# A change to a kernel

A Trainium2 kernel in raw Bass. Each change is traced through the code before it is run; then its result is given, and at the end why.

## The inputs

The reference program's inputs, by name, type and shape:

~~~text
x: float32 [64, 256, 257, 2]
L0_tok_sqrt_eig: float32 [1, 256, 257]
L0_tok_pct: float32 [257, 256, 256]
L0_attn_K: float32 [512, 512]
L0_attn_temperature: float32 [1]
L0_attn_bias: float32 [1]
L0_ffn_W: float32 [7, 160, 160]
L0_ffn_b: float32 [7, 160]
~~~

## The kernel

This version passes the check below. Parts that the changes do not touch are left out, as marked.

~~~python
from contextlib import ExitStack
import numpy as np
import concourse.bass as bass
from concourse import mybir
F32 = mybir.dt.float32
F32R = mybir.dt.float32r
U32 = mybir.dt.uint32
ACT = mybir.ActivationFunctionType
ALU = mybir.AluOpType
AX_X = mybir.AxisListType.X
P = 128
NB, NLAT, MMAX, NLON = 64, 256, 257, 512
TILES = NLAT // P
CH = NLON // P
# ... lines 15 to 18 left out
ROW = 40
OUT_LO, OUT_W = 128, 32
FAR = 1048576.0
HALF = NLON // 2
MID = 5
WCOLS = 3 * P + 224
TJ = 8
MAGIC = 12582912.0
def wait(eng, sem, value):
# ... lines 28 to 34 stand in the diff
        def sem(name):
            return ctx.enter_context(nc.semaphore(name))
        xg = sb("xg", [P, RING1, GM * 2, P])
        pg = sb("pg", [P, RING1, GM * 2, NLAT])
# ... lines 39 to 45 stand in the diff
        scaled = sem("s1_scaled")
# ... lines 47 to 52 stand in the diff
        @block.sync
        def _(sp):
            def load(g, b):
                sp.dma_start(xg[:, b], xs_in[:, bass.ds(g * GM * 2, GM * 2), :]).then_inc(loaded[b], 16)
                sp.dma_start(pg[:, b], pct_in[:, bass.ds(g * GM * 2, GM * 2), :]).then_inc(loaded[b], 16)
# ... lines 58 to 63 stand in the diff
                    load(g0 + b, b)
            sp.wait_ge(summed, GROUPS - RING1 + 1)
            sp.dma_start(xg[:, 0, 0:2], xs_in[:, GROUPS * GM * 2:, :]).then_inc(loaded[0], 16)
            sp.dma_start(pg[:, 0, 0:2], pct_in[:, GROUPS * GM * 2:, :]).then_inc(loaded[0], 16)
        @block.vector
        def _(dve):
            def scale(g, b):
                wait(dve, summed, g - 1)
                nc.vector.tensor_tensor(
                    cg[:, b % 2], xg[:, b], se_view(g), ALU.mult).then_inc(scaled, 1)
# ... lines 74 to 85 stand in the diff
                    scale(g0 + b, b)
            dve.wait_ge(loaded[0], 32 * (GROUPS // RING1 + 1))
            dve.wait_ge(summed, GROUPS - 1)
            nc.vector.tensor_tensor(
                cg[:, 0, 0:2], xg[:, 0, 0:2],
                se[:, GROUPS * GM * 2:].unsqueeze(2).to_broadcast([P, 2, P]), ALU.mult).then_inc(scaled, 1)
# ... lines 92 to 114 left out
        def _(act):
            def copy_out(g, b):
# ... lines 117 to 121 left out
                for j in range(4):
                    nc.scalar.copy(stage[:, b % 2, 2 * j:2 * j + 2, :],
                                   bank[(b % 2) * 4 + j][:, :, :]).then_inc(copied, 1)
                act.wait_ge(copied, g * 4 + 4)
                for c in range(2):
                    act.dma_start(spec[:, bass.ds(g * GM + c * NLAT, GM), :],
# ... lines 128 to 133 stand in the diff
            act.wait_ge(summed, GROUPS + 1)
            act.wait_ge(stored[0], 32 * (GROUPS // 2))
            nc.scalar.copy(stage[:, 0, 0, :], bank[0][:, 0, :]).then_inc(copied, 1)
            act.wait_ge(copied, GROUPS * 4 + 1)
            act.dma_start(spec[:, NLAT, :], stage[0:NB, 0, 0, :]).then_inc(stored[0], 16)
            act.wait_ge(stored[0], 32 * (GROUPS // 2) + 16)
            act.wait_ge(stored[1], 32 * (GROUPS // 2))
# ... lines 141 to 168 stand in the diff
        h = sb("h", [P, 4, TILES, NLON])
        xn = sb("xn", [P, 2, TILES, NLON])
        xnhi = sb("xnhi", [P, 4, TILES, NLON], F32R)
        xnlo = sb("xnlo", [P, 4, TILES, NLON], F32R)
        xThi = sb("xThi", [P, 2, CH, NLAT], F32R)
# ... lines 174 to 202 left out
        acc3 = sb("acc3", [P, 2, 3])
        pos = sb("pos", [P, 2, 3])
# ... lines 205 to 219 stand in the diff
        pe_dft = sem("pe_dft")
        pe_xT = sem("pe_xT")
# ... lines 222 to 225 left out
        pe_rank = sem("pe_rank")
# ... lines 227 to 230 left out
        act_tanh = sem("act_tanh")
# ... lines 232 to 234 left out
        act_pos = sem("act_pos")
# ... lines 236 to 259 left out
        pool_idx = sem("pool_idx")
        pool_rec = sem("pool_rec")
# ... lines 262 to 268 stand in the diff
            eng.nop(nofuse=True)
        def slots(eng, slot):
            for i in range(FIRST, LOOP[0]):
                slot(i, i % 4, lambda n: 0 <= n < NB)
            with eng.Fori(LOOP[0], LOOP[1] - 3, 4) as i0:
                for u in range(4):
                    slot(i0 + u, (LOOP[0] + u) % 4, lambda n: True)
            for i in range(LOOP[1], LAST + 1):
# ... lines 277 to 287 stand in the diff
            for n in range(4):
                load(n, n)
            def slot(i, k, has):
                if has(i + 6):
                    sp.wait_ge(pe_dft, (i + 2) * 2 + 2)
                    load(i + 6, (k + 2) % 4)
                if has(i - 2):
                    sp.wait_ge(act_out, (i - 2) * 2 + 2)
# ... lines 296 to 307 left out
        def _(pe):
# ... lines 309 to 332 left out
            def inverse_dft(n, k):
                pe.wait_ge(x_loaded[k], n * 4 + (16 - 4 * k))
                for t in range(TILES):
                    wait(pe, dve_h, (n - 1) * 4 + 2 * t + 2)
                    for q in range(2):
                        for c in range(2):
                            last = nc.tensor.matmul(ps_dft[t][:, q * HALF:(q + 1) * HALF],
                                                    xt[:, k, c * 2 + q, t * P:(t + 1) * P],
                                                    dft[:, c * 2 + q, :], start=(c == 0), stop=(c == 1))
                    last.then_inc(pe_dft, 1)
            def attend(n, k):
# ... lines 344 to 347 left out
                for t in range(TILES):
                    wait(pe, dve_h2, (n - 1) * 2 + t + 1)
                    product3(ps_av[t][:, :],
                             [(pThi[:, s, t * P:(t + 1) * P], pTlo[:, s, t * P:(t + 1) * P],
# ... lines 352 to 358 stand in the diff
            def x_T(n, k):
                pe.wait_ge(dve_xn, n * 2 + 2)
                wait(pe, dve_keylo, n * 2)
                wait(pe, act_keyhi, n * 2)
                for t in range(TILES):
                    for d in range(CH):
                        last = nc.tensor.transpose(ps_kx[t][:, d * P:(d + 1) * P],
                                                   xn[:, k % 2, t, d * P:(d + 1) * P], ident[:, :])
                    last.then_inc(pe_xT, 1)
            def logits(i, k):
# ... lines 369 to 375 stand in the diff
                                      xThi[:, k % 2, e, :], xTlo[:, k % 2, e, :]) for e in range(CH)])
                last.then_inc(pe_logit, 1)
# ... lines 378 to 398 stand in the diff
        def _(act):
            def slot(i, k, has):
                if has(i - 1):
                    act.wait_ge(pe_logit, i)
                    wait(act, pool_l, i - 1)
                    nc.scalar.activation(th[:, :, :], ps_l[:, :, :], ACT.Tanh,
                                         bias=bias[:, 0:1]).then_inc(act_tanh, 1)
# ... lines 406 to 408 left out
                    for t in range(TILES):
                        nc.scalar.activation(pr[:, t, :], lg[:, t, :], ACT.Exp, bias=nmx[:, t:t + 1],
                                             accum_out=ssum[:, (k + 1) % 2, t:t + 1]).then_inc(act_exp, 1)
                if has(i):
                    for b in range(2):
                        act.wait_ge(pe_key, i * 2 + b + 1)
# ... lines 415 to 420 stand in the diff
                    nc.scalar.copy(pThi[:, :, :], ps_pT[:, :, :]).then_inc(act_pThi, 1)
                if has(i + 1):
# ... lines 423 to 425 left out
                    nc.scalar.copy(xnhi[:, (k + 1) % 4], xn[:, (k + 1) % 2]).then_inc(act_xnhi, 1)
                if has(i - 2):
# ... lines 428 to 435 left out
                    for t in range(TILES):
                        nc.scalar.activation(o[:, k % 2, t], h2[:, k % 2, t], ACT.Identity,
                                             bias=sh2[:, k % 2, t:t + 1],
                                             scale=sc2[:, k % 2, t:t + 1]).then_inc(act_out, 1)
                if has(i + 2):
                    n = i + 2
                    for t in range(TILES):
# ... lines 443 to 453 stand in the diff
                        act.wait_ge(pe_xT, n * 2 + t + 1)
# ... lines 455 to 462 stand in the diff
            def slot(i, k, has):
                if has(i - 1):
# ... lines 465 to 546 left out
                if has(i + 1):
# ... lines 548 to 550 left out
                    nc.vector.tensor_tensor(xnlo[:, r4], xn[:, r2], xnhi[:, r4].bitcast(F32),
                                            ALU.subtract).then_inc(dve_xnlo, 1)
                    wait(dve, pe_logit, n - 1)
                    for t in range(TILES):
                        dve.wait_ge(act_xThi, n * 2 + t + 1)
                        nc.vector.tensor_tensor(xTlo[:, r2, :, t * P:(t + 1) * P],
                                                ps_kx[t][:, :].rearrange("p (d w) -> p d w", d=CH),
                                                xThi[:, r2, :, t * P:(t + 1) * P].bitcast(F32),
                                                ALU.subtract).then_inc(dve_xTlo, 1)
            nc.vector.memset(ones[:, :], 1.0).then_inc(consts_set, 1)
            nc.vector.memset(mhalf[:, :], -0.5).then_inc(consts_set, 1)
# ... lines 562 to 571 stand in the diff
            def slot(i, k, has):
                if has(i - 1):
                    pool.wait_ge(act_tanh, i)
                    wait(pool, act_exp, (i - 1) * 2)
                    nc.gpsimd.tensor_tensor(lg[:, :, :], th[:, :, :], band[:, :, :], ALU.add).then_inc(pool_l, 1)
                    pool.wait_ge(dve_max, i * 2)
                    settled(pool)
                    nc.gpsimd.tensor_scalar(nmx[:, :], mx[:, :], -1.0, None, ALU.mult).then_inc(pool_nmx, 1)
                if has(i - 2):
# ... lines 581 to 583 left out
                    nc.gpsimd.tensor_scalar(ve[:, 1, :], mv2[:, r2, :, 1], EPS, None, ALU.add).then_inc(pool_ve, 1)
# ... lines 585 to 626 left out
                if has(i - 2):
# ... lines 628 to 635 left out
                    nc.gpsimd.tensor_tensor(acc3[:, r2, 1:2], acc3[:, r2, 0:1], mask3[:, r2, 0:1],
                                            ALU.add).then_inc(pool_mask, 1)
                    pool.wait_ge(pool_mask, n * 4 + 3)
                    nc.gpsimd.tensor_tensor(acc3[:, r2, 2:3], acc3[:, r2, 1:2], mask3[:, r2, 1:2],
                                            ALU.add).then_inc(pool_mask, 1)
                    if not isinstance(n, int) or n + 1 < NB:
                        pool.wait_ge(pool_mask, n * 4 + 4)
                if has(i + 2):
                    n, r4 = i + 2, (k + 2) % 4
                    pool.wait_ge(dve_mv1, n * 2 + 2)
                    settled(pool)
                    nc.gpsimd.tensor_scalar(ve[:, 0, :], mv1[:, r4, :, 1], EPS, None, ALU.add).then_inc(pool_ve, 1)
# ... lines 648 to 678 stand in the diff
        xin = sb("xin", [64, TJ * P], F32R)
# ... lines 680 to 697 stand in the diff
        feat_part = sem("feat_part")
        feat_made = sem("feat_made")
        feat_T = sem("feat_T")
        xin_made = sem("xin_made")
        pe_layer = sem("pe_layer")
        act_relu = sem("act_relu")
# ... lines 704 to 747 stand in the diff
                nc.vector.tensor_copy(oph[:, :], r[:, :, 5]).then_inc(feat_part, 1)
                dve.wait_ge(feat_part, s * 2 + 2)
                f4 = feat[:, :, :].rearrange("p j (q w) -> p j q w", q=2)
                for at in (0, 4):
                    nc.vector.tensor_tensor(f4[:, :, :, at:at + 2], n16[:, :, :].rearrange("p j (b q) -> p j q b", q=2),
                                            v.rearrange("p j (b q) -> p j q b", q=2), ALU.subtract).then_inc(feat_made, 1)
                high = oph[:, :].bitcast(F32).unsqueeze(2).to_broadcast([P, TJ, 2])
                for at in (2, 6):
# ... lines 756 to 776 stand in the diff
                nc.vector.tensor_scalar(res[:, 2], res[:, 1], -MAGIC, 0.0, ALU.add, ALU.max).then_inc(dve_res, 1)
# ... lines 778 to 784 stand in the diff
                for q in range(2):
                    nc.vector.scalar_tensor_tensor(out=oc[:, :, q * 16:(q + 1) * 16], in0=hot[:, q * TJ:(q + 1) * TJ],
# ... lines 787 to 871 stand in the diff
                    nc.gpsimd.indirect_dma_start(
                        out=out_rows, out_offset=bass.IndirectOffsetOnAxis(ap=dest[:, j:j + 1], axis=0),
                        in_=oc[:, j, :], in_offset=None, bounds_check=NB * NLAT * (NLON // OUT_W) - 1,
# ... lines 875 to 890 stand in the diff
    dft = np.zeros((P, 4, HALF))
    for q in range(2):
        m = 2 * p + q
        angle = 2 * np.pi * np.mod(m * j, NLON) / NLON
        dft[:, q] = np.where(m == 0, 1.0, 2.0) * np.cos(angle)
        dft[:, 2 + q] = -2.0 * np.sin(angle)
    dft[0, 2] = np.cos(np.pi * j[0])
# ... lines 898 to 900 left out
    band = np.where(inside, 0.0, -10000.0).reshape(TILES, P, NLAT).transpose(1, 0, 2)
    w16 = np.tile(16.0 - np.arange(16), 4)[None, :].repeat(P, 0)
    row = (np.arange(TILES)[None, :] * P + np.arange(P)[:, None]) * 16.0 + OUT_LO // OUT_W
    tri = (np.arange(P)[:, None] < np.arange(P)[None, :])
    sel = np.zeros((64, 2))
    for at in (0, 32):
        sel[at:at + 4, 0] = 1.0
        sel[at + 4:at + 7, 1] = 1.0
    iota = np.arange(16)[None, :].repeat(P, 0)
    f = lambda a: np.ascontiguousarray(a, dtype=np.float32)
    return dict(dft=f(dft), band=f(band), w16=f(w16), row=f(row), tri=f(tri), ident=f(np.eye(P)),
                sel=f(sel), iota=f(iota))
def ffn_layout(W, b):
    T = W.transpose(0, 2, 1)
    W1 = np.zeros((64, 6, P), W.dtype)
# ... lines 916 to 920 left out
    Wm = np.zeros((P, MID, WCOLS), W.dtype)
    for w in range(MID):
        t = T[1 + w]
        Wm[:, w, 0:P] = t[0:P, 0:P]
        for g in range(4):
# ... lines 926 to 936 stand in the diff
    return dict(W1=W1, Wm=Wm, W7=W7, fb=fb)
def kernel(**inputs):
# ... lines 939 to 942 left out
    xs = x.reshape(NB, 2, P, MMAX, 2).transpose(2, 3, 1, 4, 0).reshape(P, MMAX * 2, P)
    pct = np.asarray(inputs["L0_tok_pct"]).reshape(MMAX, 2, P, NLAT).transpose(2, 0, 1, 3).reshape(P, MMAX * 2, NLAT)
    se = np.asarray(inputs["L0_tok_sqrt_eig"])[0].reshape(2, P, MMAX).transpose(1, 2, 0).reshape(P, MMAX * 2)
    K = np.asarray(inputs["L0_attn_K"]).reshape(CH, P, NLON).transpose(1, 0, 2)
    arrays = dict(xs=xs, pct=pct, se=se, K=K,
                  temp=np.asarray(inputs["L0_attn_temperature"]).reshape(1, 1),
# ... lines 949 to 959 left out
~~~

## The check

Each version is built for the chip and then run in the instruction-level simulator with its race detector on. The run must end, and the outputs must be finite and agree with the reference within bounds. A version can fail by a data race, a semaphore race, a deadlock, NaN or inf, wrong values, a read of memory that it has not written, or a refusal by the build. The simulator fills memory that was never written with NaN and refuses most reads of bytes that still belong to an earlier tile.

## Change 1, to the kernel above

~~~diff
--- before.py
+++ after.py
@@ -28,7 +28,29 @@
     if isinstance(value, int) and value <= 0:
         return
     eng.wait_ge(sem, value)
-def stage1_spectrum(nc, ctx0, xs_in, pct_in, se_in, spec, recs):
+class OnChip:
+    def __init__(self, nc, ctx):
+        def sb(name, shape, dt=F32):
+            return ctx.enter_context(nc.sbuf_tensor(name, shape, dt))
+        self.dft = sb("dft", [P, 4, HALF])
+        self.Khi = sb("Khi", [P, CH, NLON], F32R)
+        self.Klo = sb("Klo", [P, CH, NLON], F32R)
+        self.band = sb("band", [P, TILES, NLAT])
+        self.w16 = sb("w16", [P, 64])
+        self.tri = sb("tri", [P, P])
+        self.ident = sb("ident", [P, P])
+        self.temp = sb("temp", [P, 1])
+        self.bias = sb("bias", [P, 1])
+        self.rows = sb("rows", [P, TILES])
+        self.Whi = sb("Whi", [P, MID, WCOLS], F32R)
+        self.Wlo = sb("Wlo", [P, MID, WCOLS], F32R)
+        self.W1 = sb("W1", [64, 6, P], F32R)
+        self.W7 = sb("W7", [P, 8, 4])
+        self.fb = sb("fb", [P, 13])
+        self.sel = sb("sel", [64, 2])
+        self.iota = sb("iota", [P, 16])
+        self.count_i = sb("count_i", [P, 1], U32)
+def stage1_spectrum(nc, const, xs_in, pct_in, se_in, K_in, W1_in, Wm_in, others, spec, recs):
     with ExitStack() as ctx:
         def sb(name, shape, dt=F32):
             return ctx.enter_context(nc.sbuf_tensor(name, shape, dt))
@@ -39,7 +61,11 @@
         cg = sb("cg", [P, 2, GM * 2, P])
         se = sb("se", [P, MMAX * 2])
         stage = sb("stage", [P, 2, GM, NLAT])
-        rec0 = sb("rec0", [P, 32, ROW])
+        rec0 = sb("rec0", [P, 8, ROW])
+        Kf = sb("Kf", [P, CH, NLON])
+        Wf = sb("Wf", [P, MID, WCOLS])
+        W1f = sb("W1f", [64, 6, P])
+        W1h = sb("W1h", [64, 6, P], F32R)
         bank = [ctx.enter_context(nc.psum_tensor(f"s1b{i}", [P, 2, NLAT], F32)) for i in range(8)]
         se_loaded = sem("se_loaded")
         loaded = [sem(f"s1_loaded{i}") for i in range(RING1)]
@@ -47,6 +73,9 @@
         summed = sem("s1_summed")
         copied = sem("s1_copied")
         stored = [sem(f"s1_stored{i}") for i in range(2)]
+        const_loaded = sem("const_loaded")
+        const_hi = sem("const_hi")
+        const_lo = sem("const_lo")
         rec_filled = sem("rec_filled")
         rec_stored = sem("rec_stored")
         block = ctx.enter_context(nc.Block())
@@ -58,6 +87,9 @@
             sp.dma_start(se[:, :], se_in).then_inc(se_loaded, 16)
             for b in range(RING1):
                 load(b, b)
+                if b == 1:
+                    for dst, src in ((Kf[:, :, :], K_in), (Wf[:, :, :], Wm_in), (W1f[:, :, :], W1_in), *others):
+                        sp.dma_start(dst, src).then_inc(const_loaded, 16)
             with nc.sync.Fori(RING1, GROUPS - RING1 + 1, RING1) as g0:
                 for b in range(RING1):
                     sp.wait_ge(summed, g0 + (b - RING1 + 1))
@@ -74,12 +106,28 @@
             def se_view(g):
                 v = se[:, bass.ds(g * GM * 2, GM * 2)]
                 return v.unsqueeze(2).to_broadcast([P, GM * 2, P])
+            def split_weights():
+                dve.wait_ge(const_loaded, 16 * (3 + len(others)))
+                dve.wait_ge(const_hi, 3)
+                for lo, full, hi in ((const.Klo, Kf, const.Khi), (const.Wlo, Wf, const.Whi), (W1f, W1f, W1h)):
+                    nc.vector.tensor_tensor(lo[:, :, :], full[:, :, :], hi[:, :, :].bitcast(F32),
+                                            ALU.subtract).then_inc(const_lo, 1)
+                dve.wait_ge(const_lo, 3)
+                nc.vector.tensor_scalar(W1f[:, :, :], W1f[:, :, :], const.sel[:, 1:2], None, ALU.mult).then_inc(const_lo, 1)
+                dve.wait_ge(const_lo, 4)
+                nc.vector.scalar_tensor_tensor(
+                    out=const.W1[:, :, :].rearrange("p a b -> p (a b)"),
+                    in0=W1h[:, :, :].bitcast(F32).rearrange("p a b -> p (a b)"), scalar=const.sel[:, 0:1],
+                    in1=W1f[:, :, :].rearrange("p a b -> p (a b)"), op0=ALU.mult, op1=ALU.add).then_inc(const_lo, 1)
             nc.vector.memset(rec0[:, :, 1:ROW], 0.0).then_inc(rec_filled, 1)
             nc.vector.memset(rec0[:, :, 0:1], FAR).then_inc(rec_filled, 1)
             dve.wait_ge(se_loaded, 16)
             for b in range(RING1):
                 dve.wait_ge(loaded[b], 32)
                 scale(b, b)
+                if b == 1:
+                    split_weights()
+            dve.wait_ge(const_lo, 5)
             with nc.vector.Fori(RING1, GROUPS - RING1 + 1, RING1) as g0:
                 for b in range(RING1):
                     dve.wait_ge(loaded[b], g0 * (32 // RING1) + 32)
@@ -128,6 +176,10 @@
                                   stage[c * NB:(c + 1) * NB, b % 2]).then_inc(stored[b % 2], 16)
             for b in range(RING1):
                 copy_out(b, b)
+                if b == 0:
+                    act.wait_ge(const_loaded, 16 * (3 + len(others)))
+                    for hi, full in ((const.Khi, Kf), (const.Whi, Wf), (W1h, W1f)):
+                        nc.scalar.copy(hi[:, :, :], full[:, :, :]).then_inc(const_hi, 1)
             with nc.scalar.Fori(RING1, GROUPS - RING1 + 1, RING1) as g0:
                 for b in range(RING1):
                     copy_out(g0 + b, b)
@@ -141,28 +193,19 @@
         @block.gpsimd
         def _(pool):
             pool.wait_ge(rec_filled, 2)
-            view = recs.rearrange("(p q r) w -> p q r w", p=P, r=32)
-            for q in range(4):
+            view = recs.rearrange("(p q r) w -> p q r w", p=P, r=8)
+            for q in range(NLAT // 16):
                 pool.dma_start(view[:, q], rec0[:, :, :]).then_inc(rec_stored, 16)
-            pool.wait_ge(rec_stored, 64)
-def stage2_blocks(nc, ctx0, K_in, temp_in, bias_in, dft_in, band_in, weight16_in, row_in, tri_in, ident_in,
-                  spec, recs, out, count_i):
+            pool.wait_ge(rec_stored, NLAT)
+def stage2_blocks(nc, const, spec, recs, out):
     with ExitStack() as ctx:
         def sb(name, shape, dt=F32):
             return ctx.enter_context(nc.sbuf_tensor(name, shape, dt))
         def sem(name):
             return ctx.enter_context(nc.semaphore(name))
-        dft = sb("dft", [P, 4, HALF])
-        Kf = sb("Kf", [P, CH, NLON])
-        Khi = sb("Khi", [P, CH, NLON], F32R)
-        Klo = sb("Klo", [P, CH, NLON], F32R)
-        band = sb("band", [P, TILES, NLAT])
-        w16 = sb("w16", [P, 64])
-        tri = sb("tri", [P, P])
+        dft, Khi, Klo, band, w16 = const.dft, const.Khi, const.Klo, const.band, const.w16
+        tri, ident, temp, bias, rows = const.tri, const.ident, const.temp, const.bias, const.rows
         ones = sb("ones", [P, P])
-        ident = sb("ident", [P, P])
-        temp = sb("temp", [P, 1])
-        bias = sb("bias", [P, 1])
         mhalf = sb("mhalf", [P, TILES])
         xt = sb("xt", [P, 4, 4, NLAT])
         od = sb("od", [P, TILES, HALF])
@@ -205,15 +248,11 @@
         nom = sb("nom", [P, TILES])
         fidx = sb("fidx", [P, TILES])
         idx = sb("idx", [P, 4, TILES], U32)
-        rows = sb("rows", [P, TILES])
         ps_dft = [ctx.enter_context(nc.psum_tensor(f"ps_dft{i}", [P, NLON], F32)) for i in range(2)]
         ps_kx = [ctx.enter_context(nc.psum_tensor(f"ps_kx{i}", [P, NLON], F32)) for i in range(2)]
         ps_av = [ctx.enter_context(nc.psum_tensor(f"ps_av{i}", [P, NLON], F32)) for i in range(2)]
         ps_l = ctx.enter_context(nc.psum_tensor("ps_l", [P, TILES, NLAT], F32))
         ps_pT = ctx.enter_context(nc.psum_tensor("ps_pT", [P, TILES, NLAT], F32))
-        const_loaded = sem("const_loaded")
-        k_hi = sem("k_hi")
-        k_lo = sem("k_lo")
         consts_set = sem("consts_set")
         x_loaded = [sem(f"x_loaded{i}") for i in range(4)]
         out_stored = [sem(f"out_stored{i}") for i in range(2)]
@@ -262,7 +301,6 @@
         rec_sent = [sem(f"rec_sent{i}") for i in range(4)]
         cnt_stored = sem("cnt_stored")
         block = ctx.enter_context(nc.Block())
-        CONSTS = 11
         FIRST, LAST = -2, NB + 2
         LOOP = (7, NB - 5)
         def settled(eng):
@@ -277,11 +315,6 @@
                 slot(i, i % 4, lambda n: 0 <= n < NB)
         @block.sync
         def _(sp):
-            for dst, src in ((dft[:, :, :], dft_in), (Kf[:, :, :], K_in), (band[:, :, :], band_in),
-                             (w16[:, :], weight16_in), (tri[:, :], tri_in), (ident[:, :], ident_in),
-                             (temp[:, :], temp_in.to_broadcast([P, 1])), (bias[:, :], bias_in.to_broadcast([P, 1])),
-                             (rows[:, :], row_in)):
-                sp.dma_start(dst, src).then_inc(const_loaded, 16)
             def load(n, k):
                 sp.dma_start(xt[:, k].rearrange("p (h q) w -> p h (q w)", h=2),
                              spec[n].rearrange("(h p q) w -> p h (q w)", h=2, q=2)).then_inc(x_loaded[k], 16)
@@ -352,7 +385,7 @@
                                xnhi[:, k, s, :], xnlo[:, k, s, :]) for s in range(TILES)]).then_inc(pe_av, 1)
             def rank(n, k):
                 pe.wait_ge(pool_mask, n * 4 + 4)
-                pe.wait_ge(act_tanh, n + 2 if not isinstance(n, int) else min(n + 2, NB))
+                pe.wait_ge(act_tanh, n + 3 if not isinstance(n, int) else min(n + 3, NB))
                 nc.tensor.matmul(ps_l[:, 0, 0:3], tri[:, :], mask3[:, k % 2, :], start=True, stop=False)
                 nc.tensor.matmul(ps_l[:, 0, 0:3], ones[:, :], acc3[:, k % 2, :],
                                  start=False, stop=True).then_inc(pe_rank, 1)
@@ -369,7 +402,7 @@
                 pe.wait_ge(dve_keylo, i * 2 + 2)
                 pe.wait_ge(act_keyhi, i * 2 + 2)
                 wait(pe, act_tanh, i)
-                wait(pe, act_pos, i - 1)
+                wait(pe, act_pos, i - 2)
                 for t in range(TILES):
                     last = product3(ps_l[:, t, :],
                                     [(keyhi[:, e, t * P:(t + 1) * P], keylo[:, e, t * P:(t + 1) * P],
@@ -378,21 +411,18 @@
             def slot(i, k, has):
                 if has(i):
                     keys(i, k)
+                if has(i - 3):
+                    rank(i - 3, (k + 1) % 4)
                 if has(i - 1):
                     probs_T(i - 1)
                 if has(i + 2):
                     inverse_dft(i + 2, (k + 2) % 4)
                 if has(i - 1):
                     attend(i - 1, (k + 3) % 4)
-                if has(i - 2):
-                    rank(i - 2, (k + 2) % 4)
                 if has(i + 1):
                     x_T(i + 1, (k + 1) % 4)
                 if has(i):
                     logits(i, k)
-            pe.wait_ge(const_loaded, 16 * 9)
-            pe.wait_ge(k_hi, 1)
-            pe.wait_ge(k_lo, 1)
             pe.wait_ge(consts_set, 4)
             slots(nc.tensor, slot)
         @block.scalar
@@ -415,6 +445,11 @@
                         wait(act, pe_logit, i)
                         nc.scalar.copy(keyhi[:, 2 * b:2 * b + 2, :].rearrange("p e w -> p (e w)"),
                                        ps_kx[b][:, :]).then_inc(act_keyhi, 1)
+                if has(i - 3):
+                    n = i - 3
+                    act.wait_ge(pe_rank, n + 1)
+                    wait(act, pool_idx, (n - 1) * 3)
+                    nc.scalar.copy(pos[:, (k + 1) % 2, :], ps_l[:, 0, 0:3]).then_inc(act_pos, 1)
                 if has(i - 1):
                     act.wait_ge(pe_pT, i)
                     wait(act, pe_av, (i - 1) * 2)
@@ -443,11 +478,6 @@
                         act.wait_ge(pe_dft, n * 2 + t + 1)
                         wait(act, dve_h, (n - 1) * 4 + 2 * t + 2)
                         nc.scalar.copy(od[:, t, :], ps_dft[t][:, HALF:NLON]).then_inc(act_od, 1)
-                if has(i - 2):
-                    n = i - 2
-                    act.wait_ge(pe_rank, n + 1)
-                    wait(act, pool_idx, (n - 1) * 3)
-                    nc.scalar.copy(pos[:, k % 2, :], ps_l[:, 0, 0:3]).then_inc(act_pos, 1)
                 if has(i + 1):
                     n = i + 1
                     for t in range(TILES):
@@ -455,8 +485,6 @@
                         wait(act, pe_logit, n - 1)
                         nc.scalar.copy(xThi[:, (k + 1) % 2, :, t * P:(t + 1) * P],
                                        ps_kx[t][:, :].rearrange("p (d w) -> p d w", d=CH)).then_inc(act_xThi, 1)
-            act.wait_ge(const_loaded, 16 * 9)
-            nc.scalar.copy(Khi[:, :, :], Kf[:, :, :]).then_inc(k_hi, 1)
             slots(nc.scalar, slot)
         @block.vector
         def _(dve):
@@ -562,10 +590,6 @@
             nc.vector.memset(mask3[:, :, :], 0.0).then_inc(consts_set, 1)
             nc.vector.memset(acc3[:, :, :], 0.0).then_inc(consts_set, 1)
             nc.vector.memset(rec[:, :, :, :], 0.0).then_inc(consts_set, 1)
-            dve.wait_ge(const_loaded, 16 * 9)
-            dve.wait_ge(k_hi, 1)
-            nc.vector.tensor_tensor(Klo[:, :, :], Kf[:, :, :], Khi[:, :, :].bitcast(F32),
-                                    ALU.subtract).then_inc(k_lo, 1)
             slots(nc.vector, slot)
         @block.gpsimd
         def _(pool):
@@ -648,31 +672,19 @@
                     pool.wait_ge(pool_ve, (max(n - 3, 0) if isinstance(n, int) else n - 3) + n + 1)
                     wait(pool, dve_xn, (n - 3) * 2)
                     nc.gpsimd.tensor_tensor(rstd1[:, r4, :], ve[:, 0, :], mhalf[:, :], ALU.pow).then_inc(pool_rstd1, 1)
-            pool.wait_ge(const_loaded, 16 * 9)
             pool.wait_ge(consts_set, 5)
             slots(nc.gpsimd, slot)
             for r in range(4):
                 pool.wait_ge(rec_sent[r], 32 * (NB // 4))
-            nc.gpsimd.tensor_copy(count_i[:, :], pos[:, (NB - 1) % 2, 2:3])
-def stage3_ffn(nc, W1_in, Wm_in, W7_in, bias_in, sel_in, iota_in, ident_in, recs, out, count_i):
+            nc.gpsimd.tensor_copy(const.count_i[:, :], pos[:, (NB - 1) % 2, 2:3])
+def stage3_ffn(nc, const, recs, out):
     with ExitStack() as ctx:
         def sb(name, shape, dt=F32):
             return ctx.enter_context(nc.sbuf_tensor(name, shape, dt))
         def sem(name):
             return ctx.enter_context(nc.semaphore(name))
-        W1f = sb("W1f", [64, 6, P])
-        W1h = sb("W1h", [64, 6, P], F32R)
-        W1l = sb("W1l", [64, 6, P])
-        W1 = sb("W1", [64, 6, P], F32R)
-        Wf = sb("Wf", [P, MID, WCOLS])
-        Whi = sb("Whi", [P, MID, WCOLS], F32R)
-        Wlo = sb("Wlo", [P, MID, WCOLS], F32R)
-        W7 = sb("W7", [P, 5])
-        fb = sb("fb", [P, 13])
-        sel = sb("sel", [64, 2])
-        iota = sb("iota", [P, 16])
-        ident = sb("ident3", [P, P])
-        rt = sb("rt", [P, 1, TJ, ROW])
+        Whi, Wlo, W1, W7, fb, ident = const.Whi, const.Wlo, const.W1, const.W7, const.fb, const.ident
+        rt = sb("rt", [P, 2, TJ, ROW])
         n16 = sb("n16", [P, TJ, 4])
         oph = sb("oph", [P, TJ], F32R)
         feat = sb("feat", [P, TJ, 64])
@@ -680,18 +692,15 @@
         act_f = sb("act_f", [P, 2, 5, 512])
         act_hi = sb("act_hi", [P, 2, 5, 512], F32R)
         act_lo = sb("act_lo", [P, 2, 5, 512], F32R)
+        y4 = sb("y4", [4, 512])
         res = sb("res", [P, 4, 2 * TJ])
         hot = sb("hot", [P, 2 * TJ, 16])
         oc = sb("oc", [P, TJ, OUT_W])
         dest = sb("dest", [P, TJ], U32)
         ps_main = [ctx.enter_context(nc.psum_tensor(f"ps_main{i}", [P, 512], F32)) for i in range(5)]
         ps_x = [ctx.enter_context(nc.psum_tensor(f"ps_x{i}", [P, 512], F32)) for i in range(2)]
-        ps_y = ctx.enter_context(nc.psum_tensor("ps_y", [P, 2 * TJ], F32))
-        w_loaded = sem("w_loaded")
-        w_hi = sem("w_hi")
-        w_lo = sem("w_lo")
-        w1_lo = sem("w1_lo")
-        feat_zero = sem("feat_zero")
+        ps_y = ctx.enter_context(nc.psum_tensor("ps_y", [4, 512], F32))
+        start = sem("ffn_start")
         rec_loaded = sem("rec_loaded")
         rec_used = sem("rec_used")
         oc_free = sem("oc_free")
@@ -704,44 +713,41 @@
         dve_relu = sem("dve_relu")
         dve_relo = sem("dve_relo")
         pe_y = sem("pe_y")
+        act_y = sem("act_y")
+        pe_yT = sem("pe_yT")
         dve_res = sem("dve_res")
         dve_hot = sem("dve_hot")
         scattered = sem("scattered")
         block = ctx.enter_context(nc.Block())
         LAYERS = MID + 1
-        order = (0, 1, 2, 3, 4)
-        def steps(eng, body):
-            count = eng.value_load(count_i[0:1, 0:1], min_val=0, max_val=NB * NLAT)
-            with eng.Fori(0, NB * NLAT // (TJ * P)) as s:
-                with eng.If(count > s * (TJ * P)):
-                    body(s)
+        TOK = TJ * P
+        STEPS = NB * NLAT // TOK
+        def steps(eng, ahead, body):
+            count = eng.value_load(const.count_i[0:1, 0:1], min_val=0, max_val=NB * NLAT)
+            with eng.If(count > 0):
+                ahead()
+            with eng.Fori(0, STEPS, 2) as s0:
+                for u in range(2):
+                    s = s0 + u
+                    with eng.If(count > s * TOK):
+                        body(s, u, lambda: eng.If(count > (s + 1) * TOK))
         @block.sync
         def _(sp):
-            for dst, src in ((W1f[:, :, :], W1_in), (Wf[:, :, :], Wm_in), (W7[:, :], W7_in), (fb[:, :], bias_in),
-                             (sel[:, :], sel_in), (iota[:, :], iota_in), (ident[:, :], ident_in)):
-                sp.dma_start(dst, src).then_inc(w_loaded, 16)
-            def body(s):
-                sp.wait_ge(rec_used, s + 1)
-                sp.dma_start(rt[:, 0], recs[bass.ds(s * (TJ * P), TJ * P), :]
+            def load(s, u):
+                sp.dma_start(rt[:, u], recs[bass.ds(s * TOK, TOK), :]
                              .rearrange("(p j) w -> p j w", p=P)).then_inc(rec_loaded, 16)
-            steps(nc.sync, body)
+            def load_in_range(s, u):
+                load(nc.s_assert_within(s, 0, STEPS - 1), u)
+            def body(s, u, coming):
+                with coming():
+                    sp.wait_ge(rec_used, s + 1)
+                    load_in_range(s + 1, 1 - u)
+            sp.wait_ge(start, 2)
+            steps(nc.sync, lambda: load(0, 0), body)
         @block.vector
         def _(dve):
-            nc.vector.memset(feat[:, :, :], 0.0).then_inc(feat_zero, 1)
-            nc.vector.memset(rt[:, 0], 0.0).then_inc(rec_used, 1)
-            dve.wait_ge(w_loaded, 16 * 7)
-            dve.wait_ge(w_hi, 2)
-            nc.vector.tensor_tensor(Wlo[:, :, :], Wf[:, :, :], Whi[:, :, :].bitcast(F32), ALU.subtract).then_inc(w_lo, 1)
-            nc.vector.tensor_tensor(W1l[:, :, :], W1f[:, :, :], W1h[:, :, :].bitcast(F32), ALU.subtract).then_inc(w1_lo, 1)
-            dve.wait_ge(w1_lo, 1)
-            nc.vector.tensor_scalar(W1l[:, :, :], W1l[:, :, :], sel[:, 1:2], None, ALU.mult).then_inc(w1_lo, 1)
-            dve.wait_ge(w1_lo, 2)
-            nc.vector.scalar_tensor_tensor(
-                out=W1[:, :, :].rearrange("p a b -> p (a b)"), in0=W1h[:, :, :].bitcast(F32).rearrange("p a b -> p (a b)"),
-                scalar=sel[:, 0:1], in1=W1l[:, :, :].rearrange("p a b -> p (a b)"), op0=ALU.mult, op1=ALU.add).then_inc(w_lo, 1)
-            dve.wait_ge(feat_zero, 1)
-            def body(s):
-                r = rt[:, 0]
+            def features(s, u):
+                r = rt[:, u]
                 v = r[:, :, 1:5]
                 dve.wait_ge(rec_loaded, s * 16 + 16)
                 nc.vector.tensor_scalar(n16[:, :, :], v, 0.0, 16.0, ALU.is_gt, ALU.mult).then_inc(feat_part, 1)
@@ -756,21 +762,25 @@
                     nc.vector.tensor_copy(f4[:, :, :, at], high).then_inc(feat_made, 1)
                 nc.vector.tensor_tensor(f4[:, :, :, 3], r[:, :, 5].unsqueeze(2).to_broadcast([P, TJ, 2]), high,
                                         ALU.subtract).then_inc(feat_made, 1)
-                for L in range(LAYERS):
-                    for i, g in enumerate(order):
-                        done = s * (5 * LAYERS) + (5 * L + i + 1)
-                        dve.wait_ge(pe_layer, done)
-                        if L < LAYERS - 1:
-                            dve.wait_ge(act_relu, s * (5 * MID) + (5 * L + i + 1))
-                        col = (L if g < 4 else 6 + L)
-                        nc.vector.tensor_scalar(act_f[:, L % 2, g], ps_main[g][:, :], fb[:, col:col + 1], 0.0,
-                                                ALU.add, ALU.max).then_inc(dve_relu, 1)
-                        if L < LAYERS - 1:
-                            dve.wait_ge(dve_relu, done)
-                            nc.vector.tensor_tensor(act_lo[:, L % 2, g], act_f[:, L % 2, g],
-                                                    act_hi[:, L % 2, g].bitcast(F32), ALU.subtract).then_inc(dve_relo, 1)
-                dve.wait_ge(pe_y, s + 1)
-                nc.vector.tensor_scalar(res[:, 0], ps_y[:, :], fb[:, 12:13], -1.0, ALU.add, ALU.max).then_inc(dve_res, 1)
+            def relu(s, L):
+                for g in range(5):
+                    done = s * (5 * LAYERS) + (5 * L + g + 1)
+                    dve.wait_ge(pe_layer, done)
+                    if L < LAYERS - 1:
+                        dve.wait_ge(act_relu, s * (5 * MID) + (5 * L + g + 1))
+                    col = (L if g < 4 else 6 + L)
+                    nc.vector.tensor_scalar(act_f[:, L % 2, g], ps_main[g][:, :], fb[:, col:col + 1], 0.0,
+                                            ALU.add, ALU.max).then_inc(dve_relu, 1)
+                    if L < LAYERS - 1:
+                        dve.wait_ge(dve_relu, done)
+                        nc.vector.tensor_tensor(act_lo[:, L % 2, g], act_f[:, L % 2, g],
+                                                act_hi[:, L % 2, g].bitcast(F32), ALU.subtract).then_inc(dve_relo, 1)
+            def results(s, u):
+                r = rt[:, u]
+                dve.wait_ge(pe_yT, s + 1)
+                nc.vector.tensor_scalar(res[:, 0].rearrange("p (q a c) -> p q a c", q=2, a=2),
+                                        ps_x[0][:, 0:2 * TJ].rearrange("p (c q a) -> p q a c", q=2, a=2),
+                                        fb[:, 12:13], -1.0, ALU.add, ALU.max).then_inc(dve_res, 1)
                 dve.wait_ge(dve_res, s * 4 + 1)
                 nc.vector.tensor_scalar(res[:, 1], res[:, 0], 16.0, MAGIC, ALU.min, ALU.add).then_inc(dve_res, 1)
                 dve.wait_ge(dve_res, s * 4 + 2)
@@ -778,7 +788,7 @@
                 dve.wait_ge(dve_res, s * 4 + 3)
                 nc.vector.tensor_scalar(res[:, 3], res[:, 2], 15.0, None, ALU.min).then_inc(dve_res, 1)
                 dve.wait_ge(dve_res, s * 4 + 4)
-                nc.vector.tensor_tensor(hot[:, :, :], iota[:, :].unsqueeze(1).to_broadcast([P, 2 * TJ, 16]),
+                nc.vector.tensor_tensor(hot[:, :, :], const.iota[:, :].unsqueeze(1).to_broadcast([P, 2 * TJ, 16]),
                                         res[:, 3].unsqueeze(2).to_broadcast([P, 2 * TJ, 16]), ALU.is_equal).then_inc(dve_hot, 1)
                 dve.wait_ge(dve_hot, s + 1)
                 dve.wait_ge(oc_free, s + 1)
@@ -787,85 +797,119 @@
                                                    scalar=2.0, in1=r[:, :, 8 + q * 16:24 + q * 16],
                                                    op0=ALU.mult, op1=ALU.add)
                 nc.vector.tensor_copy(dest[:, :], r[:, :, 0]).then_inc(rec_used, 1)
-            steps(nc.vector, body)
+            def first():
+                features(0, 0)
+                relu(0, 0)
+            def body(s, u, coming):
+                relu(s, 1)
+                with coming():
+                    features(s + 1, 1 - u)
+                for L in range(2, LAYERS):
+                    relu(s, L)
+                with coming():
+                    relu(s + 1, 0)
+                results(s, u)
+            nc.vector.memset(feat[:, :, :], 0.0).then_inc(start, 1)
+            nc.vector.memset(rt[:, :, :, :], 0.0).then_inc(rec_used, 1)
+            nc.vector.memset(res[:, :, :], 0.0).then_inc(start, 1)
+            dve.wait_ge(start, 2)
+            steps(nc.vector, first, body)
         @block.scalar
         def _(act):
-            act.wait_ge(w_loaded, 16 * 7)
-            nc.scalar.copy(Whi[:, :, :], Wf[:, :, :]).then_inc(w_hi, 1)
-            nc.scalar.copy(W1h[:, :, :], W1f[:, :, :]).then_inc(w_hi, 1)
-            def body(s):
+            def round_in(s):
                 act.wait_ge(feat_T, s + 1)
                 for a in range(2):
                     nc.scalar.copy(xin[:, a * 512:(a + 1) * 512], ps_x[a][0:64, :]).then_inc(xin_made, 1)
-                for L in range(LAYERS - 1):
-                    for i, g in enumerate(order):
-                        act.wait_ge(pe_layer, s * (5 * LAYERS) + (5 * L + i + 1))
-                        col = (L if g < 4 else 6 + L)
-                        nc.scalar.activation(act_hi[:, L % 2, g], ps_main[g][:, :], ACT.Relu,
-                                             bias=fb[:, col:col + 1]).then_inc(act_relu, 1)
-            steps(nc.scalar, body)
+            def relu(s, L):
+                for g in range(5):
+                    act.wait_ge(pe_layer, s * (5 * LAYERS) + (5 * L + g + 1))
+                    col = (L if g < 4 else 6 + L)
+                    nc.scalar.activation(act_hi[:, L % 2, g], ps_main[g][:, :], ACT.Relu,
+                                         bias=fb[:, col:col + 1]).then_inc(act_relu, 1)
+            def first():
+                round_in(0)
+                relu(0, 0)
+            def body(s, u, coming):
+                for L in range(1, LAYERS - 1):
+                    relu(s, L)
+                with coming():
+                    round_in(s + 1)
+                    relu(s + 1, 0)
+                act.wait_ge(pe_y, s + 1)
+                nc.scalar.copy(y4[:, :], ps_y[:, :]).then_inc(act_y, 1)
+            steps(nc.scalar, first, body)
         @block.tensor
         def _(pe):
-            pe.wait_ge(w_loaded, 16 * 7)
-            pe.wait_ge(w_lo, 2)
-            def body(s):
+            def features_T(s):
                 pe.wait_ge(feat_made, s * 5 + 5)
                 pe.nop(nofuse=True)
                 for j in range(TJ):
                     last = nc.tensor.transpose(ps_x[j // 4][0:64, (j % 4) * P:(j % 4 + 1) * P], feat[:, j, :], ident[:, :])
                 last.then_inc(feat_T, 1)
+            def first_layer(s):
                 pe.wait_ge(xin_made, s * 2 + 2)
                 for g in range(4):
+                    wait(pe, dve_relu, s * (5 * LAYERS) - 4 + g)
                     nc.tensor.matmul(ps_main[g][:, :], W1[:, g // 2, :], xin[:, (g % 2) * 512:(g % 2 + 1) * 512],
                                      start=True, stop=True).then_inc(pe_layer, 1)
+                wait(pe, dve_relu, s * (5 * LAYERS))
                 for g in range(4):
                     last = nc.tensor.matmul(ps_main[4][:, :], W1[:, 2 + g, :], xin[:, (g % 2) * 512:(g % 2 + 1) * 512],
                                             start=(g == 0), stop=(g == 3))
                 last.then_inc(pe_layer, 1)
+            def layer(s, L):
+                src = (L - 1) % 2
+                def ready(g):
+                    pe.wait_ge(dve_relo, s * (5 * MID) + (5 * (L - 1) + g + 1))
+                def product(out_ap, lo, hi, cols, g, start, stop):
+                    w = L - 1
+                    nc.tensor.matmul(out_ap, Whi[lo:hi, w, cols], act_hi[lo:hi, src, g], start=start, stop=False)
+                    nc.tensor.matmul(out_ap, Whi[lo:hi, w, cols], act_lo[lo:hi, src, g], start=False, stop=False)
+                    return nc.tensor.matmul(out_ap, Wlo[lo:hi, w, cols], act_hi[lo:hi, src, g], start=False, stop=stop)
+                def main(g):
+                    ready(g)
+                    product(ps_main[g][:, :], 0, P, slice(0, P), g, True, False)
+                def rest(g):
+                    product(ps_main[g][:, :], 32 * g, 32 * g + 32, slice(P, 2 * P), 4, False, True).then_inc(pe_layer, 1)
+                for g in range(4):
+                    main(g)
+                ready(4)
+                for g in range(4):
+                    rest(g)
+                for g in range(4):
+                    at = 2 * P + 96 - 32 * g
+                    product(ps_main[4][:, :], 0, P, slice(at, at + P), g, g == 0, False)
+                product(ps_main[4][:, :], 0, P, slice(2 * P + 224, 3 * P + 224), 4, False, True).then_inc(pe_layer, 1)
+            def last_layer(s):
+                pe.wait_ge(dve_relu, s * (5 * LAYERS) + 5 * LAYERS)
+                for g in range(5):
+                    last = nc.tensor.matmul(ps_y[:, :], W7[:, g, :], act_f[:, (LAYERS - 1) % 2, g],
+                                            start=(g == 0), stop=(g == 4))
+                last.then_inc(pe_y, 1)
+            def results_T(s):
+                pe.wait_ge(act_y, s + 1)
+                for c in range(4):
+                    last = nc.tensor.matmul(ps_x[0][:, c * 4:c * 4 + 4], y4[:, c * P:(c + 1) * P], ident[0:4, 0:4],
+                                            start=True, stop=True)
+                last.then_inc(pe_yT, 1)
+            def first():
+                features_T(0)
+                first_layer(0)
+            def body(s, u, coming):
                 for L in range(1, LAYERS):
-                    src = (L - 1) % 2
-                    def ready(i):
-                        pe.wait_ge(dve_relo, s * (5 * MID) + (5 * (L - 1) + i + 1))
-                    def product(out_ap, lo, hi, cols, g, start, stop):
-                        w = L - 1
-                        nc.tensor.matmul(out_ap, Whi[lo:hi, w, cols], act_hi[lo:hi, src, g], start=start, stop=False)
-                        nc.tensor.matmul(out_ap, Whi[lo:hi, w, cols], act_lo[lo:hi, src, g], start=False, stop=False)
-                        return nc.tensor.matmul(out_ap, Wlo[lo:hi, w, cols], act_hi[lo:hi, src, g], start=False, stop=stop)
-                    def main(g):
-                        ready(g)
-                        product(ps_main[g][:, :], 0, P, slice(0, P), g, True, False)
-                    def rest(g):
-                        product(ps_main[g][:, :], 32 * g, 32 * g + 32, slice(P, 2 * P), 4, False, True).then_inc(pe_layer, 1)
-                    main(0)
-                    main(1)
-                    main(2)
-                    ready(4)
-                    rest(0)
-                    rest(1)
-                    rest(2)
-                    main(3)
-                    rest(3)
-                    for g in range(4):
-                        at = 2 * P + 96 - 32 * g
-                        product(ps_main[4][:, :], 0, P, slice(at, at + P), g, g == 0, False)
-                    product(ps_main[4][:, :], 0, P, slice(2 * P + 224, 3 * P + 224), 4, False, True).then_inc(pe_layer, 1)
-                pe.wait_ge(dve_relu, s * (5 * LAYERS) + 5 * LAYERS)
-                for q in range(2):
-                    for j in range(TJ):
-                        g = q * 2 + j // 4
-                        c = slice((j % 4) * P, (j % 4 + 1) * P)
-                        a = (LAYERS - 1) % 2
-                        nc.tensor.matmul(ps_y[:, q * TJ + j:q * TJ + j + 1], act_f[:, a, g, c], W7[:, 0:1],
-                                         start=True, stop=False)
-                        last = nc.tensor.matmul(ps_y[:, q * TJ + j:q * TJ + j + 1], act_f[:, a, 4, c], W7[:, 1 + g:2 + g],
-                                                start=False, stop=True)
-                last.then_inc(pe_y, 1)
-            steps(nc.tensor, body)
+                    layer(s, L)
+                    if L == LAYERS - 2:
+                        with coming():
+                            features_T(s + 1)
+                with coming():
+                    first_layer(s + 1)
+                last_layer(s)
+                results_T(s)
+            steps(nc.tensor, first, body)
         @block.gpsimd
         def _(pool):
-            nc.gpsimd.memset(oc[:, :, :], 0.0).then_inc(oc_free, 1)
             out_rows = out.rearrange("n k (g w) -> (n k g) w", w=OUT_W)
-            def body(s):
+            def body(s, u, coming):
                 pool.wait_ge(rec_used, s + 2)
                 pool.nop(nofuse=True)
                 for j in range(TJ):
@@ -875,16 +919,21 @@
                         oob_is_err=False).then_inc(scattered, 16)
                 pool.wait_ge(scattered, s * (16 * TJ) + 16 * TJ)
                 pool.sem_inc(oc_free, 1)
-            steps(nc.gpsimd, body)
+            nc.gpsimd.memset(oc[:, :, :], 0.0).then_inc(oc_free, 1)
+            steps(nc.gpsimd, lambda: pool.nop(), body)
 def build(nc, xs, pct, se, K, temp, bias, W1, Wm, W7, fb, dft, band, w16, row, tri, ident, sel, iota, out):
     ctx = ExitStack()
     with ctx:
         spec = nc.dram_tensor("spec", (NB, 2 * NLAT, NLAT), F32, kind="Internal").ap()
         recs = nc.dram_tensor("recs", (NB * NLAT, ROW), F32, kind="Internal").ap()
-        count_i = ctx.enter_context(nc.sbuf_tensor("count_i", [P, 1], U32))
-        stage1_spectrum(nc, ctx, xs, pct, se, spec, recs)
-        stage2_blocks(nc, ctx, K, temp, bias, dft, band, w16, row, tri, ident, spec, recs, out, count_i)
-        stage3_ffn(nc, W1, Wm, W7, fb, sel, iota, ident, recs, out, count_i)
+        const = OnChip(nc, ctx)
+        others = [(const.dft[:, :, :], dft), (const.band[:, :, :], band), (const.w16[:, :], w16), (const.tri[:, :], tri),
+                  (const.ident[:, :], ident), (const.temp[:, :], temp.to_broadcast([P, 1])),
+                  (const.bias[:, :], bias.to_broadcast([P, 1])), (const.rows[:, :], row), (const.W7[:, :, :], W7),
+                  (const.fb[:, :], fb), (const.sel[:, :], sel), (const.iota[:, :], iota)]
+        stage1_spectrum(nc, const, xs, pct, se, K, W1, Wm, others, spec, recs)
+        stage2_blocks(nc, const, spec, recs, out)
+        stage3_ffn(nc, const, recs, out)
 def constants():
     p = np.arange(P)[:, None].astype(np.float64)
     j = np.arange(HALF)[None, :].astype(np.float64)
@@ -926,11 +975,11 @@
             Wm[32 * g:32 * g + 32, w, P:2 * P] = t[P:, 0:P]
             Wm[32 * g:32 * g + 32, w, 2 * P + 224 + 32 * g:2 * P + 256 + 32 * g] = t[P:, P:]
         Wm[:, w, 2 * P + 96:2 * P + 128] = t[0:P, P:]
-    W7 = np.zeros((P, 5), W.dtype)
-    W7[:, 0] = T[6, 0:P, 2]
+    W7 = np.zeros((P, 8, 4), W.dtype)
     fb = np.zeros((P, 13), b.dtype)
     for g in range(4):
-        W7[32 * g:32 * g + 32, 1 + g] = T[6, P:, 2]
+        W7[:, g, g] = T[6, 0:P, 2]
+        W7[32 * g:32 * g + 32, 4, g] = T[6, P:, 2]
         fb[32 * g:32 * g + 32, 6:12] = b[0:6, P:].T
     fb[:, 0:6] = b[0:6, 0:P].T
     fb[:, 12] = b[6, 2]
~~~

### Trace

1. Hunks in diff order, without judgement.
- `OnChip`: 18 constant tensors that live through all stages.
- Stage 1: `rec0` shrinks to 8 rows; `Kf`, `Wf`, `W1f`, `W1h` and `const_loaded`, `const_hi`, `const_lo` are added. SP loads the constants after `load(1, 1)`, ACT rounds them after `copy_out(0, 0)`, DVE runs `split_weights` after `scale(1, 1)`. The `recs` fill becomes 16 DMAs.
- Stage 2: constant loads and waits go. `rank` moves from block i-2 to i-3; its `act_tanh` count and the `act_pos` count in `logits` change; the ACT `pos` copy moves ahead of `pThi`.
- Stage 3: `rt` gets two slots, `ps_y` becomes [4, 512], `y4`, `act_y`, `pe_yT` and `start` are added. Steps are unrolled by two, with step s+1 begun inside step s.
- Host: `W7` becomes [P, 8, 4].

2. SBUF of stage 1. Constants per partition: 4096 + 8192 + 8192 + 2048 + 256 + 512 + 512 + 4 + 4 + 8 + 12160 + 12160 + 3072 + 128 + 52 + 8 + 64 + 4 = 51472 bytes. With GM = 8 (four banks of two rows per group), `cg` is 16384, `se` 2056, `stage` 16384, `rec0` 1280, `Kf` 8192, `Wf` 12160, `W1f` and `W1h` 3072 each: 62600. Each ring slot of `xg` and `pg` takes 8192 + 16384 = 24576. RING1 stands in the left-out lines. With RING1 = 4 the total is 51472 + 62600 + 98304 = 212376, under the limit of about 208 KiB by a few hundred bytes, before any padding. With RING1 = 2 it is far below. No overflow follows from the printed lines.

3. Does the stage 1 split deadlock or read early? SP issues 3 + 12 DMAs, so `const_loaded` reaches 240 = `16 * (3 + len(others))`, without an intervening wait. ACT finishes group 0, which needs only scale 0, then makes three rounded copies. DVE has done scale 0 and 1 before it waits for `const_hi` 3. The in-place `W1f` subtract follows ACT's read through that wait; the multiply by `sel` waits for `const_lo` 3, the merge into `const.W1` for 4. The product comes from `dve.wait_ge(const_lo, 5)`. Closed.

4. `recs` fill: 128 × 16 × 8 = 16384 rows. 16 DMAs give `rec_stored` = 256 = NLAT, the value waited for. Closed.

5. Stage 2 rank. In slot i, `rank(i - 3, ...)` waits for `act_tanh` n + 3 = i, so tanh of block i-1 has left `ps_l`. `logits(i)` waits for `act_pos` i - 2, exactly the copy of block i-3. At slot 3 that is 1, the first copy; at slot 63 it is 61, block 60. The last slot, 66, ranks block 63 with `min(n + 3, NB)` = 64. Parity: block i-3 has k index (k+1)%4, used for both `mask3` and `pos`.

6. Can ACT and PE lock up there? ACT's copy waits for `pe_rank` i - 2; PE issues that rank after `keys(i)`, before anything that needs ACT's later `pThi`. `pool_mask` for block i-3 belongs to pool slot i-1. No cycle shows. At the tail, slots 64 to 66 have no `logits`; the order of `pos` copies there depends on the pool's index lines, which are left out. No fault is claimed.

7. Stage 3 PSUM: five `ps_main`, two `ps_x`, one `ps_y`: eight banks, each [.., 512] fp32 = 2 KiB. `ps_x[0]` has two uses. `features_T(s+1)` writes it, ACT reads it in `round_in(s+1)`, and later `results_T(s)` writes 16 columns after `act_y`, which ACT raises after that read. DVE reads the columns in `results(s)`; `features_T(s+2)` needs `feat_made` from DVE instructions after the `dve_res` wait. Closed.

8. Is `ps_main` overwritten early? `first_layer(s+1)` waits for `dve_relu` at 30(s+1) - 4 + g; relu of layer 5, bank g, raises it to 30s + 25 + g + 1, the same number. `act_hi` slot 0 is read by layer 5 of step s and rewritten for step s+1 only after `pe_layer` of the following first layer; the Trainium skill's TensorE page says MATMULs complete in program order. Closed.

9. Values of the last layer. `W7[:, g, g]` and `W7[32g.., 4, g]` give row g of `ps_y` the block's main and remainder product. `results_T` places chunk c, row g at column 4c + g; the read `(c q a)` to `(q a c)` yields 8q + 4a + c, the old q*TJ + j order. K = 4 operands start at partition 0 and are fp32. `y4` is rewritten only after `pe_y`, behind the earlier `results_T`. Closed.

10. Records ring, now with two slots. Producer lines: `.then_inc(rec_loaded, 16)` for every load, whatever its slot. Consumer: `dve.wait_ge(rec_loaded, s * 16 + 16)`. SP's gate before load s+1: `sp.wait_ge(rec_used, s + 1)`. `rec_used` starts with the one increment from the `rt` memset, then gets one per `results`.
- Start: SP waits `start` 2, issues `load(0, 0)` into `rt[:, 0]`. In body(0), if count > 1024, it waits `rec_used` >= 1. The memset already met that, so `load(1, 1)` is issued at once.

11. Is anything making load 0 complete before load 1 starts? SP has no wait on `rec_loaded`, and `rec_used` 1 comes from the memset, not from DVE's use of step 0. So both DMAs can be in flight on one semaphore while DVE waits for `rec_loaded` >= 16 in `features(0, 0)`. The DMA page of the Trainium skill states that such a count climbs by engine completions, that completion is not FIFO per issuing engine, and that two in-flight DMAs on one semaphore let the wait pass with the first not fully landed. The wait at 16 can therefore be met by a mixture of load 0's and load 1's increments.

12. Does it recur? For s = 1, load 2 needs `rec_used` 2, raised by `results(0)`. DVE ran `features(1)` before that, waiting for `rec_loaded` 32, so load 1 has landed. A middle trip, s = 7, gates load 8 on `rec_used` 8, from `results(6)`, after `features(7)`. Only the first pair overlaps. The old code had one slot and gated load s on `results(s-1)`, so no two loads overlapped.

13. Other places. `scattered` is waited for in full groups of 128. The second load's row at s = 15 lies behind `coming()`, false there since count cannot exceed 16384. `feat` is rewritten after `pe_layer` of layer 1. No further fault shows.

14. Forecast. The one fault is the shared `rec_loaded`: the wait for 16 is ambiguous as soon as more than 1024 records exist, since the memset's increment frees the second load. The count depends on data, which is the main doubt, together with how strictly the detector treats two loads of one queue. A stale read of `rt` would be its consequence; the semaphore itself is the first thing to be reported.

Verdict before the run: it fails with a semaphore race (chance of passing: 30 in 100).

### Result

The version failed with a semaphore race.

~~~text
SemaphoreRace: DVE (I-6266) waits for semaphore $170 rec_loaded >= 16, which can be met by SP (I-6186) (incremented it to 16) and also by SP (I-6214) (incremented it to 32): on hardware the wait may pass after either.
~~~

## Trying a fix

Step 11 found this fault: SP I-6186 is load(0, 0), I-6214 is load(1, 1), and DVE I-6266 is the wait in features(0, 0), rec_loaded $170 >= 16. Each slot of rt needs its own semaphore, which keeps the early second load.

~~~diff
--- before.py
+++ after.py
@@ -702,5 +702,5 @@
         ps_y = ctx.enter_context(nc.psum_tensor("ps_y", [4, 512], F32))
         start = sem("ffn_start")
-        rec_loaded = sem("rec_loaded")
+        rec_loaded = [sem(f"rec_loaded{i}") for i in range(2)]
         rec_used = sem("rec_used")
         oc_free = sem("oc_free")
@@ -736,5 +736,5 @@
             def load(s, u):
                 sp.dma_start(rt[:, u], recs[bass.ds(s * TOK, TOK), :]
-                             .rearrange("(p j) w -> p j w", p=P)).then_inc(rec_loaded, 16)
+                             .rearrange("(p j) w -> p j w", p=P)).then_inc(rec_loaded[u], 16)
             def load_in_range(s, u):
                 load(nc.s_assert_within(s, 0, STEPS - 1), u)
@@ -750,5 +750,5 @@
                 r = rt[:, u]
                 v = r[:, :, 1:5]
-                dve.wait_ge(rec_loaded, s * 16 + 16)
+                dve.wait_ge(rec_loaded[u], s * 8 + (16 - 8 * u))
                 nc.vector.tensor_scalar(n16[:, :, :], v, 0.0, 16.0, ALU.is_gt, ALU.mult).then_inc(feat_part, 1)
                 nc.vector.tensor_copy(oph[:, :], r[:, :, 5]).then_inc(feat_part, 1)
~~~

Slot 0 counts 16, 32 at steps 0, 2; slot 1 counts 16, 32 at steps 1, 3, as s * 8 + (16 - 8 * u) gives. Load s + 2 waits for rec_used s + 2, raised by results(s), after DVE's wait for load s, so one slot never has two loads in flight. One more semaphore is taken. The main risk is a later fault in the unrolled steps that this report hid. Chance of passing: 83 in 100.

The patched version passed the check.

The run confirms the forecast: the two counts close the race and no later fault showed in the checked data, though the patched version was not run on a chip. The patch cures the fault: DVE's wait now counts one slot's loads alone. It keeps the early second load and every other part of the change, at the price of one more semaphore. The printed lines show no other place to mend. The change's other hunks passed together, none tested alone.

## Why change 1 failed

The deciding rule is on the DMA page of the Trainium skill: two in-flight DMAs on one semaphore can let a wait for the first one's count pass before the first has landed, seen on trn2 as stale partitions. Before the change the same wait was safe, because each load s waited for the `rec_used` of step s-1, so only one load was ever outstanding. On a chip DVE could therefore read stale rows of `rt`; this was not run on one.

The trace in hindsight. The trace's forecast of a semaphore race was right, and steps 10 to 12 decided it. Step 2 rested on an unprinted RING1, and step 6 on left-out pool lines. One sentence of step 3 is wrong: the value in `const.W1` comes from the `scalar_tensor_tensor`, and `dve.wait_ge(const_lo, 5)` only waits for it to finish. The result settles step 14's two doubts: the checked data has more than 1024 records, since a second load was issued, and the detector does object to a wait that either of two loads from one queue can meet. The patched version keeps the edits of steps 3 to 9, for which the trace claimed no fault, and passes with them.

To carry over. When a one-slot DMA ring becomes two slots with a prefetch, check whether the initial credit lets the second load start before the first is waited for. More generally, a wait for a count races with an uncounted increment that can meet it in place of a counted one and is ordered neither after the wait nor after the increments that the wait counts. A completion semaphore per slot removes this and keeps the prefetch; holding the second load back until the first has landed also removes it, but gives up the overlap of the two loads.
